# First Runge-Kutta stage reworked: cubic and linear parts written to separate PSUM slots, a four-way reduce, all four p rows summed at once

A Trainium2 kernel in raw Bass, reviewed for correctness before it was run.

## The reference

~~~python
import numpy as np
import jax
import jax.numpy as jnp
def _softmax(x, axis=-1):
    return jax.nn.softmax(x, axis=axis)
def _gelu(x):
    return jax.nn.gelu(x, approximate=True)
def _silu(x):
    return jax.nn.silu(x)
def _sigmoid(x):
    return jax.nn.sigmoid(x)
def _layernorm(x, axis=-1, eps=1e-05):
    m = jnp.mean(x, axis=axis, keepdims=True)
    v = jnp.var(x, axis=axis, keepdims=True)
    return (x - m) / jnp.sqrt(v + eps)
def _scatter_add(tgt, idx, src, axis=0):
    return tgt.at[idx].add(src)
def _segment_sum(src, seg, n):
    return jax.ops.segment_sum(src, seg, n)
kernel_name = 'mk_adaln_ffn_d1_seqx_r4_bbe53a'
def setup_inputs(seed: int=0):
    np.random.seed(seed)
    _w = jnp.asarray
    def _rec_inputs():
        import jax
        import jax.numpy as jnp
        _rk = jax.random.key(seed)
        x = 8.748e-05 + 1 * jax.random.normal(jax.random.fold_in(_rk, 1), (8, 256, 512), jnp.float32)
        _lenS = 256 - jax.random.randint(jax.random.fold_in(_rk, 7), (8,), 0, max(1, 256 // 4) + 1, jnp.int32)
        _lenS2 = 256 - jax.random.randint(jax.random.fold_in(_rk, 8), (8,), 0, max(1, 256 // 4) + 1, jnp.int32)
        cond_2048 = -9.80646e-05 + 1.00041 * jax.random.normal(jax.random.fold_in(_rk, 11), (8, 512), jnp.float32)
        return (x, cond_2048)
    x, cond_2048 = _rec_inputs()
    def _L0_cond_setup():
        import jax, jax.numpy as jnp
        import numpy as np
        DT = 0.01
        EPSILON = 0.08
        ALPHA = 0.7
        BETA = 0.8
        CLAMP = 20.0
        B, T, N = (64, 128, 512)
        def _derivative(q, p, drive, coupling, bias):
            i_couple = jnp.tanh(q) @ coupling.T
            dq = q - q ** 3 / 3.0 - p + drive + i_couple + bias
            dp = EPSILON * (q + ALPHA - BETA * p)
            return (dq, dp)
        def _rk4_step(q, p, drive, coupling, bias):
            dq1, dp1 = _derivative(q, p, drive, coupling, bias)
            dq2, dp2 = _derivative(q + 0.5 * DT * dq1, p + 0.5 * DT * dp1, drive, coupling, bias)
            dq3, dp3 = _derivative(q + 0.5 * DT * dq2, p + 0.5 * DT * dp2, drive, coupling, bias)
            dq4, dp4 = _derivative(q + DT * dq3, p + DT * dp3, drive, coupling, bias)
            q_next = q + DT / 6.0 * (dq1 + 2 * dq2 + 2 * dq3 + dq4)
            p_next = p + DT / 6.0 * (dp1 + 2 * dp2 + 2 * dp3 + dp4)
            q_next = jnp.clip(q_next, -CLAMP, CLAMP)
            p_next = jnp.clip(p_next, -CLAMP, CLAMP)
            return (q_next, p_next)
        key = jax.random.key(seed)
        k1, k2, k3, k4 = jax.random.split(key, 4)
        return {'q0': jax.random.normal(k1, (B, N), dtype=jnp.float32), 'p0': jax.random.normal(k2, (B, N), dtype=jnp.float32), 'input_drive_seq': jax.random.normal(k3, (B, T, N), dtype=jnp.float32), 'coupling': jax.random.normal(k4, (N, N), dtype=jnp.float32) * 0.01, 'bias': jnp.zeros((N,), dtype=jnp.float32)}
    _L0_cond_all = _L0_cond_setup()
    _L0_cond_in = {k: v for k, v in _L0_cond_all.items() if k in ('coupling', 'bias')}
    del _L0_cond_all
    def _L0_ffn_setup():
        import jax, jax.numpy as jnp
        import numpy as np
        _FP4_LUT = jnp.array([0.0, 0.5, 1.0, 1.5, 2.0, 3.0, 4.0, 6.0, -0.0, -0.5, -1.0, -1.5, -2.0, -3.0, -4.0, -6.0], dtype=jnp.float32)
        GROUP_SIZE = 128
        EPS = 1e-06
        def _dequant_fp4(packed_i32, scales_f16, group_size):
            out_f, in_p = packed_i32.shape
            w = packed_i32.astype(jnp.uint32)
            shifts = jnp.arange(8, dtype=jnp.uint32) * 4
            nib = w[:, :, None] >> shifts & jnp.uint32(15)
            vals = _FP4_LUT[nib.astype(jnp.int32)].reshape(out_f, in_p * 8)
            s = scales_f16.astype(jnp.float32).T
            s_full = jnp.repeat(s, group_size, axis=1)
            return vals * s_full
        key = jax.random.key(seed)
        k1, k2, k3, k4, k5 = jax.random.split(key, 5)
        B, S, H, I = (4, 512, 512, 1408)
        x = jax.random.normal(k1, (B, S, H), dtype=jnp.float32)
        gate_up_packed = jax.random.randint(k2, (2 * I, H // 8), 0, 2147483647, dtype=jnp.int32)
        gate_up_scales = jax.random.uniform(k3, (H // GROUP_SIZE, 2 * I), dtype=jnp.float32).astype(jnp.float16)
        down_packed = jax.random.randint(k4, (H, I // 8), 0, 2147483647, dtype=jnp.int32)
        down_scales = jax.random.uniform(k5, (I // GROUP_SIZE, H), dtype=jnp.float32).astype(jnp.float16)
        return {'x': x, 'gate_up_packed': gate_up_packed, 'gate_up_scales': gate_up_scales, 'down_packed': down_packed, 'down_scales': down_scales}
    _L0_ffn_all = _L0_ffn_setup()
    _L0_ffn_in = {k: v for k, v in _L0_ffn_all.items() if k in ('gate_up_packed', 'gate_up_scales', 'down_packed', 'down_scales')}
    del _L0_ffn_all
    return {'x': x, 'cond_2048': cond_2048, 'L0_cond_coupling': _L0_cond_in['coupling'], 'L0_cond_bias': _L0_cond_in['bias'], 'L0_ffn_gate_up_packed': _L0_ffn_in['gate_up_packed'], 'L0_ffn_gate_up_scales': _L0_ffn_in['gate_up_scales'], 'L0_ffn_down_packed': _L0_ffn_in['down_packed'], 'L0_ffn_down_scales': _L0_ffn_in['down_scales']}
def reference(x, cond_2048, L0_cond_coupling, L0_cond_bias, L0_ffn_gate_up_packed, L0_ffn_gate_up_scales, L0_ffn_down_packed, L0_ffn_down_scales):
    import jax
    import jax.numpy as jnp
    def _L0_cond_ref(q0, p0, input_drive_seq, coupling, bias):
        import jax, jax.numpy as jnp
        import numpy as np
        DT = 0.01
        EPSILON = 0.08
        ALPHA = 0.7
        BETA = 0.8
        CLAMP = 20.0
        B, T, N = (64, 128, 512)
        def _derivative(q, p, drive, coupling, bias):
            i_couple = jnp.tanh(q) @ coupling.T
            dq = q - q ** 3 / 3.0 - p + drive + i_couple + bias
            dp = EPSILON * (q + ALPHA - BETA * p)
            return (dq, dp)
        def _rk4_step(q, p, drive, coupling, bias):
            dq1, dp1 = _derivative(q, p, drive, coupling, bias)
            dq2, dp2 = _derivative(q + 0.5 * DT * dq1, p + 0.5 * DT * dp1, drive, coupling, bias)
            dq3, dp3 = _derivative(q + 0.5 * DT * dq2, p + 0.5 * DT * dp2, drive, coupling, bias)
            dq4, dp4 = _derivative(q + DT * dq3, p + DT * dp3, drive, coupling, bias)
            q_next = q + DT / 6.0 * (dq1 + 2 * dq2 + 2 * dq3 + dq4)
            p_next = p + DT / 6.0 * (dp1 + 2 * dp2 + 2 * dp3 + dp4)
            q_next = jnp.clip(q_next, -CLAMP, CLAMP)
            p_next = jnp.clip(p_next, -CLAMP, CLAMP)
            return (q_next, p_next)
        drive_tbn = jnp.swapaxes(input_drive_seq, 0, 1)
        def scan_fn(carry, drive):
            q, p = carry
            q, p = _rk4_step(q, p, drive, coupling, bias)
            return ((q, p), q)
        (_, _), q_trace_tbn = jax.lax.scan(scan_fn, (q0, p0), drive_tbn)
        return jnp.swapaxes(q_trace_tbn, 0, 1)
    def _L0_ffn_ref(x, gate_up_packed, gate_up_scales, down_packed, down_scales):
        import jax, jax.numpy as jnp
        import numpy as np
        _FP4_LUT = jnp.array([0.0, 0.5, 1.0, 1.5, 2.0, 3.0, 4.0, 6.0, -0.0, -0.5, -1.0, -1.5, -2.0, -3.0, -4.0, -6.0], dtype=jnp.float32)
        GROUP_SIZE = 128
        EPS = 1e-06
        def _dequant_fp4(packed_i32, scales_f16, group_size):
            out_f, in_p = packed_i32.shape
            w = packed_i32.astype(jnp.uint32)
            shifts = jnp.arange(8, dtype=jnp.uint32) * 4
            nib = w[:, :, None] >> shifts & jnp.uint32(15)
            vals = _FP4_LUT[nib.astype(jnp.int32)].reshape(out_f, in_p * 8)
            s = scales_f16.astype(jnp.float32).T
            s_full = jnp.repeat(s, group_size, axis=1)
            return vals * s_full
        I = gate_up_packed.shape[0] // 2
        w_gu = _dequant_fp4(gate_up_packed, gate_up_scales, GROUP_SIZE)
        w_down = _dequant_fp4(down_packed, down_scales, GROUP_SIZE)
        gate_up = jnp.einsum('bsh,oh->bso', x, w_gu)
        gate, up = (gate_up[..., :I], gate_up[..., I:])
        h = jax.nn.silu(gate) * up
        y = jnp.einsum('bsi,hi->bsh', h, w_down)
        rms = jnp.sqrt(jnp.mean(y * y, axis=-1, keepdims=True) + EPS)
        return y / rms
    x = x + _L0_ffn_ref(_L0_cond_ref(cond_2048, cond_2048, x, L0_cond_coupling, L0_cond_bias), L0_ffn_gate_up_packed, L0_ffn_gate_up_scales, L0_ffn_down_packed, L0_ffn_down_scales)
    return x
_drawn_inputs = setup_inputs
def setup_inputs(seed=0):
    import zlib
    import numpy as np
    out = dict(_drawn_inputs(seed))
    spreads = {'L0_cond_bias': (0.0, 0.1)}
    factors = {}
    for name, (base, spread) in spreads.items():
        noise = np.random.default_rng([zlib.crc32(name.encode()), seed]).standard_normal(out[name].shape)
        drawn = base * np.exp(spread * noise) if base else spread * noise
        out[name] = jnp.asarray(drawn.astype(out[name].dtype))
    for name, factor in factors.items():
        out[name] = (out[name] * factor).astype(out[name].dtype)
    return out
~~~

## The kernel before

This version passed the check below.

~~~python
from contextlib import ExitStack
import numpy as np
import concourse.bass as bass
from concourse import mybir
F32 = mybir.dt.float32
F16 = mybir.dt.float16
I32 = mybir.dt.int32
ALU = mybir.AluOpType
ACT = mybir.ActivationFunctionType
AX = mybir.AxisListType
B, T, N = 8, 256, 512
I = 1408
P = 128
KT = N // P
HC = KT // 2
HB = HC * B
STEPS = 16
BLOCKS = T // STEPS
STAGES = 4 * STEPS
HS = STEPS // 2
TOK = STEPS * B
UNITS = I // P
UW = 2 * KT * P + N
COPIES = 2
DT, EPSILON, ALPHA, BETA, CLAMP = 0.01, 0.08, 0.7, 0.8, 20.0
S = 65536.0
CH = DT / 2
AH = CH * EPSILON
COEF = [CH, 2 * CH, CH / 3]
STAGE_COEF = [0, 0, 1, 2]
assert COEF[1] == 2 * COEF[0]
MADE = [0, 2]
LOW_CUTS = [0, 704, 1376, 2048]
LOW_PIECES = len(LOW_CUTS) - 1
def linear_parts():
    r, p, q1, q2, q3, q4, one = np.eye(7)
    a, b = AH, BETA
    p2 = p + a * (q1 + ALPHA * one - b * p)
    p3 = p + a * (q2 + ALPHA * one - b * p2)
    p4 = p + 2 * a * (q3 + ALPHA * one - b * p3)
    p_next = (-p + p2 + 2 * p3 + p4 + a * (q4 + ALPHA * one - b * p4)) / 3
    return np.stack([q1 + CH * (r - p), q1 + CH * (r - p2), q1 + 2 * CH * (r - p3),
                     (-q1 + q2 + 2 * q3 + q4 + CH * (r - p4)) / 3, p_next])
BY_R, BY_P, BY_Q1, BY_Q2, BY_Q3, BY_Q4, BY_ONE = range(7)
P_SHIFT = ALPHA / BETA
def shifted_parts():
    linear = linear_parts()
    linear[:, BY_ONE] += linear[:, BY_P] * P_SHIFT
    linear[-1, BY_ONE] -= P_SHIFT
    assert abs(linear[-1, BY_ONE]) < 1e-12 and linear[-1, BY_R] == 0
    return linear
LINEAR = shifted_parts()
ROWS = len(LINEAR) - 1
SUM_R_PARTS = ROWS * KT
BY_OWN = [float(x) for x in LINEAR[-1]]
P_UNIT = BY_OWN[BY_Q4]
P_ALL = float(np.float32(LINEAR[0, BY_P] * P_UNIT))
def row_unit(i):
    at = np.float32(LINEAR[i, BY_P] * P_UNIT / P_ALL).view(np.int32)
    near = [float((at + np.int32(k)).view(np.float32)) for k in range(-4, 5)]
    qs = LINEAR[i, BY_Q1:BY_Q1 + i]
    return min(near, key=lambda unit: abs(sum(float(np.float32(x / unit)) * unit - x for x in qs)))
UNIT = [1.0] + [row_unit(i) for i in range(1, ROWS)]
BY = LINEAR[:-1] / np.array(UNIT)[:, None]
P_SUM = [1.0, BY_OWN[BY_P] / (BY_OWN[BY_Q3] / P_UNIT), 1.0, BY_OWN[BY_Q3] / P_UNIT]
assert abs(P_SUM[1] * P_SUM[3] * P_UNIT / BY_OWN[BY_Q1] - 1) < 2.0 ** -23
assert abs(P_SUM[3] * P_UNIT / BY_OWN[BY_Q2] - 1) < 2.0 ** -23
CUBE = [COEF[STAGE_COEF[i]] / (3 * S * S) for i in range(4)]
OWN = [COEF[STAGE_COEF[i]] + float(LINEAR[i, BY_Q1 + i]) for i in range(4)]
UNPACK_BUFS = 4
FP4_BITS = 2.0 ** 14
EPS = 1e-6
LOCALS = STEPS * 18
FFN_FIRST = 0
DOWN_PARTS = 4
OUT_CUTS = [0, 176, 344, 512]
OUT_PARTS = len(OUT_CUTS) - 1
class Schedule:
    def __init__(self):
        gate_ups = [(u, j) for u in range(UNITS) for j in range(2 * KT)]
        downs = [(u, j) for u in range(UNITS) for j in range(DOWN_PARTS)]
        products = len(gate_ups) + len(downs)
        assert len(gate_ups) == 2 * len(downs)
        def stage(n):
            return FFN_FIRST + n * STAGES // products
        gate_up_at = [stage(n + n // 2) for n in range(len(gate_ups))]
        done = [gate_up_at[(u + 1) * 2 * KT - 1] for u in range(UNITS)]
        self.silu = {s + 1: u for u, s in enumerate(done)}
        ready = []
        for s in done:
            ready.append(max([s + 2, *(x + 1 for x in ready[-1:])]))
            ready[-1] += (2 - ready[-1]) % 4
        self.h32 = {s: u for u, s in enumerate(ready)}
        lag = 0
        while any(stage(3 * (DOWN_PARTS * u + lag) + 2) < s for u, s in enumerate(ready)):
            lag += 1
        self.pe = {}
        for n, (u, j) in enumerate(downs):
            self.pe.setdefault(stage(3 * (n + lag) + 2), []).append(("down", u, j))
        for n, (u, j) in enumerate(gate_ups):
            self.pe.setdefault(gate_up_at[n], []).append(("gate_up", u, j))
        self.norm_sum = max(self.pe) + 1
        self.norm_root = self.norm_sum + 1
        taken = {s % STAGES for s in ready}
        free = [s for s in range(self.norm_sum + 3, 2 * STAGES) if s % 4 == 2 and s % STAGES not in taken]
        self.norm_out = {s: n for n, s in enumerate(free[:OUT_PARTS])}
        self.end = max(self.norm_out) + 1
SCHEDULE = Schedule()
assert UNITS % 2 == 1
class Signals:
    def __init__(self, new, tag, parity):
        self.parity = parity
        made = []
        def sem(name):
            made.append(new(f"{name}_{tag}"))
            return made[-1]
        self.q_ready = sem("q_ready")
        self.tanh_hi = sem("tanh_hi")
        self.tanh_32 = sem("tanh_32")
        self.tanh_lo = sem("tanh_lo")
        self.squared = sem("squared")
        self.first_half = sem("first_half")
        self.second_half = sem("second_half")
        self.local = sem("local")
        self.clipped = sem("clipped")
        self.other_cleared = sem("other_cleared")
        self.sum_r_ready = sem("sum_r_ready")
        self.drive_lo = sem("drive_lo")
        self.drive_hi = sem("drive_hi")
        self.gu_ready = sem("gu_ready")
        self.silu_ready = sem("silu_ready")
        self.h32_ready = sem("h32_ready")
        self.down_done = sem("down_done")
        self.sumsq_ready = sem("sumsq_ready")
        self.rinv_ready = sem("rinv_ready")
        self.out_ready = sem("out_ready")
        self.xres_in = sem("xres_in")
        self.osb_free = sem("osb_free")
        self.range = range(made[0].num, made[-1].num + 1)
        assert len(self.range) == len(made)
def program(nc, x, drive, cond_t, coupling_t, bias_t, packed, scales, out):
    ctx = ExitStack()
    def sb(name, shape, dt=F32):
        return ctx.enter_context(nc.sbuf_tensor(name, shape, dt))
    def sem(name):
        return ctx.enter_context(nc.semaphore(name))
    with ctx:
        coup = sb("coup", [P, KT, N])
        scaled = [sb("scaled", [P, KT, N]), coup]
        wscan = sb("wscan", [P, 3, 2, KT, N], F16)
        hist = [sb(f"hist{i}", [P, KT, STEPS, B]) for i in range(2)]
        q_raw = sb("q_raw", [P, KT, B])
        p_state = sb("p_state", [P, KT, B])
        p_part = [sb(f"p_part{i}", [P, KT, B]) for i in range(4)]
        th = [sb(f"th{i}", [P, KT, 2, B], F16) for i in range(2)]
        t32 = sb("t32", [P, KT, B])
        q_sq = sb("q_sq", [P, KT, B])
        q_cub = sb("q_cub", [P, KT, B])
        constant = sb("constant", [P, ROWS, KT])
        sum_r = sb("sum_r", [P, STEPS, ROWS, KT, B])
        with_p = sb("with_p", [P, ROWS, KT, B])
        with_q1 = [sb(f"with_q1_{i}", [P, KT, B]) for i in (1, 2, 3)]
        with_q2 = [sb(f"with_q2_{i}", [P, KT, B]) for i in (2, 3)]
        with_q3 = sb("with_q3", [P, KT, B])
        bias = sb("bias", [P, KT])
        dr = sb("dr", [P, STEPS, KT, B])
        wffn = sb("wffn", [P, UNITS, UW])
        raw = [sb(f"raw{i}", [P, UW], I32) for i in range(UNPACK_BUFS)]
        sc = sb("sc", [1, UNITS, UW], F16)
        ones = sb("ones", [1, P], F16)
        nib = [sb(f"nib{i}", [P, UW], I32) for i in range(2)]
        shift = sb("shift", [P, 1], I32)
        silu = [sb(f"silu{i}", [P, TOK]) for i in range(2)]
        h32 = [sb(f"h32_{i}", [P, TOK]) for i in range(2)]
        junk = sb("junk", [P, N])
        sumsq = sb("sumsq", [P, 1])
        meansq = sb("meansq", [P, 1])
        rinv = sb("rinv", [P, 1])
        mhalf = sb("mhalf", [P, 1])
        xres = sb("xres", [P, N])
        osb = sb("osb", [P, N])
        APART = 256
        scan_ps = ctx.enter_context(nc.psum_tensor("scan_ps", [P, 8 * APART], F32))
        gu_ps = [ctx.enter_context(nc.psum_tensor(f"gu_ps{i}", [P, 512], F32)) for i in range(2)]
        y_ps = [ctx.enter_context(nc.psum_tensor(f"y_ps{i}", [P, N], F32)) for i in range(2)]
        wide_prod, three = [], []
        for half in range(2):
            slots = scan_ps[:, half * 5 * APART:(half * 5 + 3) * APART].rearrange("p (k r) -> p k r", k=3)
            own = slots[:, :, 0:HB]
            wide_prod.append(slots[:, half:half + 2, 0:COPIES * HB].rearrange("p k (r e) -> p k r e", r=COPIES))
            three.append(own.rearrange("p k (c b) -> p c b k", b=B))
        middle = scan_ps[:, 2 * APART:8 * APART].rearrange("p (h r) -> p h r", h=2)
        local_ps = middle[:, :, 0:HB]
        q_stage = [middle[:, :, (4 + i) * HB:(5 + i) * HB] for i in range(3)]
        def flat(tile):
            return tile.rearrange("p k n -> p (k n)")
        def halves(tile):
            return tile.rearrange("p (h c) b -> p h (c b)", h=2)
        scan_in = sem("scan_in")
        loaded = sem("loaded")
        coup_in = sem("coup_in")
        raw_in = [sem(f"raw_in{i}") for i in range(UNPACK_BUFS)]
        iota_done = sem("iota_done")
        scales_in = sem("scales_in")
        ones_set = sem("ones_set")
        scales_wide = sem("scales_wide")
        setup_link = sem("setup_link")
        constants = sem("constants")
        coup_hi = sem("coup_hi")
        coup_low = sem("coup_low")
        sums_set = sem("sums_set")
        dq_w32 = sem("dq_w32")
        stored = sem("stored")
        signals = [Signals(sem, "even", 0), Signals(sem, "odd", 1)]
        def wait_unit(engine, name, f, g, u):
            if u >= 2:
                engine.wait_ge(name(f), u - 1)
            elif g:
                engine.wait_ge(name(g), UNITS - 1 + u)
        def gate_up(pe, f, g, u, j):
            b = (u + f.parity) % 2
            half, kt = divmod(j, KT)
            if j == 0:
                wait_unit(pe, lambda s: s.h32_ready, f, g, u)
            i = nc.tensor.matmul(gu_ps[b][:, half * P:(half + 1) * P], wffn[:, u, j * P:(j + 1) * P],
                                 hist[1 - f.parity][:, kt].rearrange("p t b -> p (t b)"),
                                 start=(kt == 0), stop=(kt == KT - 1))
            if j == 2 * KT - 1:
                i.then_inc(f.gu_ready, 1)
        def down(pe, f, u, j):
            b = (u + f.parity) % 2
            if j == 0:
                pe.wait_ge(f.h32_ready, u + 1)
            cols = slice(j * N // DOWN_PARTS, (j + 1) * N // DOWN_PARTS)
            i = nc.tensor.matmul(y_ps[f.parity][:, cols], h32[b][:, :], wffn[:, u, 2 * KT * P:][:, cols],
                                 start=(u == 0 and j == 0), stop=(u == UNITS - 1), skip_group_check=True)
            if j == DOWN_PARTS - 1:
                i.then_inc(f.down_done, 1)
        def ffn_silu(act, f, g, u):
            b = (u + f.parity) % 2
            act.wait_ge(f.gu_ready, u + 1)
            wait_unit(act, lambda s: s.h32_ready, f, g, u)
            nc.scalar.activation(silu[b][:, :], gu_ps[b][:, 0:P], ACT.Silu,
                                 scale=1.0 / S).then_inc(f.silu_ready, 1)
        def ffn_h32(dve, f, g, u):
            b = (u + f.parity) % 2
            dve.wait_ge(f.silu_ready, u + 1)
            wait_unit(dve, lambda s: s.down_done, f, g, u)
            nc.vector.scalar_tensor_tensor(h32[b][:, :], gu_ps[b][:, P:2 * P], 1.0 / S,
                                           silu[b][:, :], ALU.mult, ALU.mult).then_inc(f.h32_ready, 1)
        def norm_sum(act, f):
            act.wait_ge(f.down_done, UNITS)
            nc.scalar.activation(junk[:, :], y_ps[f.parity][:, :], ACT.Square,
                                 accum_out=sumsq[:, 0:1]).then_inc(f.sumsq_ready, 1)
        def norm_root(pool, f):
            pool.wait_ge(f.sumsq_ready, 1)
            nc.gpsimd.tensor_scalar(meansq[:, :], sumsq[:, :], 1.0 / N, EPS,
                                    ALU.mult, ALU.add).then_inc(f.rinv_ready, 1)
            pool.wait_ge(f.rinv_ready, 1)
            nc.gpsimd.tensor_tensor(rinv[:, :], meansq[:, :], mhalf[:, :], ALU.pow).then_inc(f.rinv_ready, 1)
        def norm_out(dve, f, n):
            if n == 0:
                dve.wait_ge(f.rinv_ready, 2)
                dve.wait_ge(f.xres_in, 16)
                dve.wait_ge(f.osb_free, 1)
            c = slice(OUT_CUTS[n], OUT_CUTS[n + 1])
            nc.vector.scalar_tensor_tensor(osb[:, c], y_ps[f.parity][:, c], rinv[:, 0:1], xres[:, c],
                                           ALU.mult, ALU.add).then_inc(f.out_ready, 1)
        def act_ffn(act, plan, f, g, s):
            if s in plan.silu:
                ffn_silu(act, f, g, plan.silu[s])
            if s == plan.norm_sum:
                norm_sum(act, f)
        def dve_ffn(dve, plan, f, g, s):
            if s in plan.h32:
                ffn_h32(dve, f, g, plan.h32[s])
            if s in plan.norm_out:
                norm_out(dve, f, plan.norm_out[s])
        def pe_ffn(pe, plan, f, g, s):
            for kind, u, j in plan.pe.get(s, []):
                if kind == "gate_up":
                    gate_up(pe, f, g, u, j)
                else:
                    down(pe, f, u, j)
        def sum_drive(n, half, done):
            row, c = divmod(n, KT)
            steps = slice(half * HS, (half + 1) * HS)
            nc.scalar.activation(sum_r[:, steps, row, c, :], dr[:, steps, c, :], ACT.Identity,
                                 bias=constant[:, row, c:c + 1],
                                 scale=float(BY[row, BY_R] * S)).then_inc(done, 1)
        def sp_store(sp, f, k):
            sp.wait_ge(f.out_ready, OUT_PARTS)
            sp.dma_start(x_rows(out, k), osb[:, :]).then_inc(stored, 16)
            sp.wait_ge(stored, 16)
            sp.sem_inc(stored, -16)
        def sp_residual(sp, f, k):
            sp.sem_inc(f.osb_free, 1)
            sp.dma_start(xres[:, :], x_rows(x, k)).then_inc(f.xres_in, 16)
        def x_rows(ap, k):
            return ap.rearrange("b (k t) n -> k t b n", t=STEPS)[k]
        with nc.Block() as block:
            @block.sync
            def _(sp):
                def load_unit(u):
                    b = u % UNPACK_BUFS
                    if u >= UNPACK_BUFS:
                        sp.wait_ge(dq_w32, u - UNPACK_BUFS + 1)
                    words = packed[u].unsqueeze(1)
                    sp.dma_start(raw[b][:, :], words.to_broadcast([P // 8, 8, UW])).then_inc(raw_in[b], 16)
                load_unit(0)
                sp.dma_start(q_raw[:, :, :], cond_t).then_inc(scan_in, 16)
                sp.dma_start(bias[:, :], bias_t).then_inc(scan_in, 16)
                for u in range(1, UNPACK_BUFS):
                    load_unit(u)
                for half in range(2):
                    sp.dma_start(dr[:, half * HS:(half + 1) * HS], drive[half]).then_inc(loaded, 16)
                load_unit(UNPACK_BUFS)
                sp.dma_start(coup[:, :, :], coupling_t).then_inc(coup_in, 16)
                for u in range(UNPACK_BUFS + 1, UNITS):
                    load_unit(u)
                sp.wait_ge(loaded, 32)
            @block.tensor
            def _(pe):
                pe.wait_ge(ones_set, 1)
                pe.wait_ge(scales_in, 16)
                for u in range(UNITS):
                    if u:
                        pe.wait_ge(dq_w32, u)
                    for n in range(UW // 512):
                        cols = slice(n * 512, (n + 1) * 512)
                        nc.tensor.matmul(scan_ps[:, cols], ones[0:1, :], sc[0:1, u, cols],
                                         start=True, stop=True).then_inc(scales_wide, 1)
            @block.gpsimd
            def _(pool):
                nc.gpsimd.memset(ones[0:1, :], 1.0).then_inc(ones_set, 1)
                nc.gpsimd.iota(shift[:, :], [[0, 1]], base=P - 1, channel_multiplier=-1).then_inc(iota_done, 1)
                nc.gpsimd.memset(mhalf[:, :], -0.5)
                for i, n in enumerate(MADE):
                    pool.wait_ge(coup_hi, 2 * (i + 1))
                    for piece in range(LOW_PIECES):
                        u = UNITS - LOW_PIECES * len(MADE) + LOW_PIECES * i + piece
                        pool.wait_ge(setup_link, 2 + 2 * (u + 1))
                        c = slice(LOW_CUTS[piece], LOW_CUTS[piece + 1])
                        nc.gpsimd.tensor_tensor(flat(wscan[:, n, 1])[:, c], flat(scaled[i][:, :, :])[:, c],
                                                flat(wscan[:, n, 0])[:, c], ALU.subtract).then_inc(coup_low, 1)
            @block.scalar
            def _(act):
                nc.scalar.dma_start(sc[0:1, :, :], scales.unsqueeze(0)).then_inc(scales_in, 16)
                nc.scalar.preload_act_table(ACT.Silu)
                act.wait_ge(loaded, 32)
                act.wait_ge(constants, ROWS)
                for n in range(SUM_R_PARTS):
                    sum_drive(n, 0, sums_set)
                act.wait_ge(coup_in, 16)
                for i, n in enumerate(MADE):
                    nc.scalar.activation(wscan[:, n, 0], coup[:, :, :], ACT.Copy,
                                         scale=COEF[n] * S).then_inc(coup_hi, 1)
                    nc.scalar.activation(scaled[i][:, :, :], coup[:, :, :], ACT.Copy,
                                         scale=COEF[n] * S).then_inc(coup_hi, 1)
                act.wait_ge(coup_hi, 1)
                nc.scalar.activation(wscan[:, 1, 0], wscan[:, 0, 0], ACT.Copy, scale=2.0)
                act.wait_ge(coup_low, LOW_PIECES)
                nc.scalar.activation(wscan[:, 1, 1], wscan[:, 0, 1], ACT.Copy, scale=2.0)
            @block.vector
            def _(dve):
                count = [0]
                def link(ins):
                    count[0] += 1
                    ins.then_inc(setup_link, 1)
                    dve.wait_ge(setup_link, count[0])
                dve.wait_ge(scan_in, 32)
                nc.vector.tensor_scalar(p_state[:, :, :], q_raw[:, :, :], -P_SHIFT, S / P_UNIT, ALU.add, ALU.mult)
                nc.vector.tensor_scalar(hist[1][:, :, STEPS - 1, :], q_raw[:, :, :], S, None, ALU.mult)
                for row in range(ROWS):
                    nc.vector.tensor_scalar(constant[:, row], bias[:, :], float(BY[row, BY_R] * S),
                                            float(BY[row, BY_ONE] * S), ALU.mult, ALU.add).then_inc(constants, 1)
                dve.wait_ge(constants, ROWS)
                dve.wait_ge(iota_done, 1)
                link(nc.vector.tensor_scalar(shift[:, :], shift[:, :], 7, 2, ALU.bitwise_and,
                                             ALU.logical_shift_left))
                link(nc.vector.tensor_copy(q_raw[:, :, :], hist[1][:, :, STEPS - 1, :]))
                def unpack(u):
                    b = u % UNPACK_BUFS
                    bits = nib[u % 2]
                    dve.wait_ge(raw_in[b], 16 * (u // UNPACK_BUFS + 1))
                    link(nc.vector.tensor_scalar(bits[:, :], raw[b][:, :], shift[:, 0:1], -(1 << 28),
                                                 ALU.logical_shift_left, ALU.bitwise_and))
                    link(nc.vector.tensor_scalar(bits[:, :], bits[:, :], 3, 0x8E000000 - (1 << 32),
                                                 ALU.arith_shift_right, ALU.bitwise_and))
                    fp4 = bits[:, :].bitcast(F16).rearrange("p (n two) -> p n two", two=2)[:, :, 1]
                    dve.wait_ge(scales_wide, UW // 512 * (u + 1))
                    nc.vector.scalar_tensor_tensor(wffn[:, u, :], fp4, FP4_BITS, scan_ps[:, 0:UW],
                                                   ALU.mult, ALU.mult).then_inc(dq_w32, 1)
                for u in range(UNITS):
                    unpack(u)
                dve.wait_ge(sums_set, SUM_R_PARTS)
                p_rows = p_state[:, :, :].unsqueeze(1).to_broadcast([P, ROWS, KT, B])
                nc.vector.scalar_tensor_tensor(with_p[:, :], p_rows, P_ALL, sum_r[:, 0], ALU.mult, ALU.add)
        def q_half(i, half):
            if i == 0:
                return q_raw[:, half * HC:(half + 1) * HC, :]
            return q_stage[i - 1][:, half].rearrange("p (c b) -> p c b", b=B)
        def jobs(now, before, ffn, rest, s):
            here = []
            if rest and STAGES + s < SCHEDULE.end:
                here.append((SCHEDULE, before, now, STAGES + s))
            if ffn:
                here.append((SCHEDULE, now, before if rest else None, s))
            return here
        def sp_block(sp, k, now, before, ffn, rest):
            if before:
                sp.wait_ge(before.sum_r_ready, 2 * SUM_R_PARTS)
            sp.dma_start(dr[:, 0:HS], drive[2 * k + 2]).then_inc(now.drive_lo, 16)
            if rest:
                sp_store(sp, before, k - 2)
            if ffn:
                sp_residual(sp, now, k - 1)
            sp.wait_ge(now.sum_r_ready, SUM_R_PARTS)
            sp.dma_start(dr[:, HS:STEPS], drive[2 * k + 3]).then_inc(now.drive_hi, 16)
        def pe_block(pe, now, before, ffn, rest):
            def couple(s, part, k_half, n_half, tanh_parts=2):
                w, t_in = STAGE_COEF[s % 4], th[s % 2]
                for c in range(HC):
                    for kt in range(k_half * HC, (k_half + 1) * HC):
                        cols = slice((n_half * HC + c) * P, (n_half * HC + c + 1) * P)
                        to = wide_prod[n_half][:, :, :, c * B:(c + 1) * B]
                        first = part == 1 and k_half == 0 and c == 0 and kt == 0
                        last = part == 0 and k_half == 1 and c == HC - 1 and kt == KT - 1
                        both = tanh_parts == 2
                        moving = t_in[:, kt, :, :].unsqueeze(2).to_broadcast([P, 2, COPIES, B])
                        i = nc.tensor.matmul(to if both else to[:, 0], wscan[:, w, part, kt, cols],
                                             moving if both else moving[:, 0],
                                             start=first, stop=last, skip_group_check=True)
                return i
            for s in range(STAGES):
                pe.wait_ge(now.tanh_hi, 2 * s + 1)
                couple(s, 1, 0, 0, 1)
                if s:
                    pe.wait_ge(now.q_ready, 2 * s)
                elif before:
                    pe.wait_ge(before.q_ready, 2 * STAGES)
                couple(s, 1, 0, 1, 1)
                pe.wait_ge(now.tanh_hi, 2 * s + 2)
                couple(s, 1, 1, 0, 1)
                pe.wait_ge(now.tanh_lo, 2 * s + 1)
                couple(s, 0, 0, 0)
                couple(s, 0, 0, 1)
                pe.wait_ge(now.tanh_lo, 2 * s + 2)
                couple(s, 0, 1, 0).then_inc(now.first_half, 1)
                couple(s, 1, 1, 1)
                couple(s, 0, 1, 1).then_inc(now.second_half, 1)
                if ffn and s == FFN_FIRST:
                    pe.wait_ge(before.clipped, STEPS)
                for job in jobs(now, before, ffn, rest, s):
                    pe_ffn(pe, *job)
        def act_block(act, now, before, ffn, rest):
            for s in range(STAGES):
                for half in range(2):
                    c = slice(half * HC, (half + 1) * HC)
                    q = q_half(s % 4, half)
                    if s:
                        act.wait_ge(now.q_ready, 2 * s - 1 + half)
                    elif before:
                        act.wait_ge(before.q_ready, 2 * STAGES - 1 + half)
                    nc.scalar.activation(th[s % 2][:, c, 0, :], q, ACT.Tanh,
                                         scale=1.0 / S).then_inc(now.tanh_hi, 1)
                    nc.scalar.activation(t32[:, c, :], q, ACT.Tanh,
                                         scale=1.0 / S).then_inc(now.tanh_32, 1)
                if s % 4:
                    nc.scalar.activation(halves(q_sq[:, :, :]), q_stage[s % 4 - 1], ACT.Square,
                                         scale=CUBE[s % 4] ** 0.5).then_inc(now.squared, 1)
                if s == 1 and before:
                    act.wait_ge(before.drive_hi, 16)
                if s == 2 * SUM_R_PARTS:
                    act.wait_ge(now.drive_lo, 16)
                if s < 2 * SUM_R_PARTS and s % 2 == 1:
                    sum_drive(s // 2, 1, now.sum_r_ready)
                if s >= 2 * SUM_R_PARTS and s % 2 == 0:
                    sum_drive(s // 2 - SUM_R_PARTS, 0, now.sum_r_ready)
                for job in jobs(now, before, ffn, rest, s):
                    act_ffn(act, *job)
        def dve_block(dve, now, before, ffn, rest):
            linear = [with_p[:, 0], with_q1[0][:, :, :], with_q2[0][:, :, :], with_q3[:, :, :]]
            count = [0]
            def local(ins):
                count[0] += 1
                ins.then_inc(now.local, 1)
                return count[0]
            def add(to, x, factor, base):
                return local(nc.vector.scalar_tensor_tensor(to, x, factor, base, ALU.mult, ALU.add))
            def low_part(s, half):
                c = slice(half * HC, (half + 1) * HC)
                dve.wait_ge(now.tanh_32, 2 * s + 1 + half)
                nc.vector.tensor_tensor(th[s % 2][:, c, 1, :], t32[:, c, :], th[s % 2][:, c, 0, :],
                                        ALU.subtract).then_inc(now.tanh_lo, 1)
            def square_first(q):
                return local(nc.vector.scalar_tensor_tensor(q_sq[:, :, :], q, CUBE[0], q, ALU.mult, ALU.mult))
            def cube_first(q):
                return local(nc.vector.scalar_tensor_tensor(q_cub[:, :, :], q_sq[:, :, :], OWN[0], q,
                                                            ALU.subtract, ALU.mult))
            def cube(s):
                i = s % 4
                dve.wait_ge(now.squared, s - s // 4)
                return local(nc.vector.scalar_tensor_tensor(halves(q_cub[:, :, :]), halves(q_sq[:, :, :]), OWN[i],
                                                            q_stage[i - 1], ALU.subtract, ALU.mult))
            def local_in(s):
                i = s % 4
                nc.vector.scalar_tensor_tensor(local_ps, halves(linear[i]), UNIT[i], halves(q_cub[:, :, :]),
                                               ALU.mult, ALU.subtract).then_inc(now.first_half, 1)
            def add_p(step, first, rows):
                p_rows = p_state[:, :, :].unsqueeze(1).to_broadcast([P, rows, KT, B])
                return add(with_p[:, first:first + rows], p_rows, P_ALL, sum_r[:, step % STEPS, first:first + rows])
            def add_q(to, row, column, q, base):
                return add(to[:, :, :], q, float(BY[row, column]), base)
            def add_staged(to, row, column, base):
                q = q_stage[column - BY_Q2]
                return add(halves(to[:, :, :]), q, float(BY[row, column]), halves(base[:, :, :]))
            def add_p_staged(i):
                return add(halves(p_part[i][:, :, :]), halves(p_part[i - 1][:, :, :]), P_SUM[i], q_stage[i - 1])
            def clip(to, signal):
                nc.vector.tensor_scalar(to, q_raw[:, :, :], -CLAMP * S, CLAMP * S, ALU.max, ALU.min).then_inc(signal, 1)
            def ffn_part(s):
                for job in jobs(now, before, ffn, rest, s):
                    dve_ffn(dve, *job)
            def finish(s):
                i = s % 4
                following = (i + 1) % 4
                dve.wait_ge(now.first_half, 2 * s + 2)
                nc.vector.tensor_reduce(q_half(following, 0), three[0], AX.X, ALU.add).then_inc(now.q_ready, 1)
                dve.wait_ge(now.second_half, s + 1)
                nc.vector.tensor_reduce(q_half(following, 1), three[1], AX.X, ALU.add).then_inc(now.q_ready, 1)
            for t in range(STEPS):
                q1 = hist[now.parity][:, :, t - 1, :] if t else hist[1 - now.parity][:, :, STEPS - 1, :]
                s = 4 * t
                if t == STEPS - 1 and before:
                    dve.wait_ge(now.other_cleared, 1)
                if t == 0 and before:
                    dve.wait_ge(before.local, LOCALS)
                if t == 0 and before:
                    dve.wait_ge(before.sum_r_ready, 2 * SUM_R_PARTS)
                if t == HS:
                    dve.wait_ge(now.sum_r_ready, SUM_R_PARTS)
                if t:
                    dve.wait_ge(now.local, count[0])
                add_p(t, 0, 3)
                if t == 1 and rest:
                    dve.wait_ge(before.gu_ready, UNITS)
                if t:
                    dve.wait_ge(now.q_ready, 2 * s)
                    clip(q1, now.clipped)
                elif before:
                    dve.wait_ge(before.q_ready, 2 * STAGES)
                    clip(q1, before.clipped)
                if t:
                    dve.wait_ge(now.clipped, t)
                elif before:
                    dve.wait_ge(before.clipped, STEPS)
                squared = square_first(q1)
                low_part(s, 0)
                low_part(s, 1)
                dve.wait_ge(now.local, squared)
                cubed = cube_first(q1)
                add_q(with_q1[0], 1, BY_Q1, q1, with_p[:, 1])
                dve.wait_ge(now.local, cubed)
                local_in(s)
                add_q(with_q1[1], 2, BY_Q1, q1, with_p[:, 2])
                finish(s)
                s = 4 * t + 1
                row3 = add_p(t, 3, 1)
                add(p_part[0][:, :, :], p_state[:, :, :], P_SUM[0], q1)
                dve.wait_ge(now.local, row3)
                add_q(with_q1[2], 3, BY_Q1, q1, with_p[:, 3])
                low_part(s, 0)
                low_part(s, 1)
                cubed = cube(s)
                add_staged(with_q2[0], 2, BY_Q2, with_q1[1])
                dve.wait_ge(now.local, cubed)
                local_in(s)
                add_staged(with_q2[1], 3, BY_Q2, with_q1[2])
                p2 = add_p_staged(1)
                finish(s)
                s = 4 * t + 2
                ffn_part(s)
                low_part(s, 0)
                low_part(s, 1)
                cubed = cube(s)
                dve.wait_ge(now.local, p2)
                add_p_staged(2)
                dve.wait_ge(now.local, cubed)
                local_in(s)
                p3 = add_staged(with_q3, 3, BY_Q3, with_q2[1])
                finish(s)
                s = 4 * t + 3
                low_part(s, 0)
                low_part(s, 1)
                cubed = cube(s)
                dve.wait_ge(now.local, p3)
                p4 = add_p_staged(3)
                dve.wait_ge(now.local, cubed)
                local_in(s)
                dve.wait_ge(now.local, p4)
                local(nc.vector.tensor_scalar(p_state[:, :, :], p_part[3][:, :, :],
                                              (-CLAMP - P_SHIFT) * S / P_UNIT, (CLAMP - P_SHIFT) * S / P_UNIT,
                                              ALU.max, ALU.min))
                finish(s)
            assert count[0] == LOCALS
        def pool_block(pool, now, before, ffn, rest):
            for s in range(STAGES):
                for plan, f, _, at in jobs(now, before, ffn, rest, s):
                    if at == plan.norm_root:
                        norm_root(pool, f)
            if before:
                pool.wait_ge(now.clipped, HS)
                pool.wait_ge(now.xres_in, 16)
                pool.wait_ge(now.down_done, 2)
                pool.wait_ge(now.drive_lo, 16)
                if rest:
                    pool.wait_ge(before.out_ready, OUT_PARTS)
                nc.gpsimd.sem_clear(before.range)
                pool.sem_inc(now.other_cleared, 1)
        def sp_tail(sp, now, before):
            sp_store(sp, before, BLOCKS - 2)
            sp_residual(sp, now, BLOCKS - 1)
            sp_store(sp, now, BLOCKS - 1)
            sp.wait_ge(before.drive_hi, 16)
        def pe_tail(pe, now, before):
            for s in range(STAGES, SCHEDULE.end):
                pe_ffn(pe, SCHEDULE, before, now, s)
            pe.wait_ge(before.clipped, STEPS)
            for s in range(SCHEDULE.end):
                pe_ffn(pe, SCHEDULE, now, before, s)
        def act_tail(act, now, before):
            for s in range(STAGES, SCHEDULE.end):
                act_ffn(act, SCHEDULE, before, now, s)
            for s in range(SCHEDULE.end):
                act_ffn(act, SCHEDULE, now, before, s)
        def dve_tail(dve, now, before):
            dve.wait_ge(before.q_ready, 2 * STAGES)
            nc.vector.tensor_scalar(hist[before.parity][:, :, STEPS - 1, :], q_raw[:, :, :], -CLAMP * S, CLAMP * S,
                                    ALU.max, ALU.min).then_inc(before.clipped, 1)
            for s in range(STAGES, SCHEDULE.end):
                dve_ffn(dve, SCHEDULE, before, now, s)
            for s in range(SCHEDULE.end):
                dve_ffn(dve, SCHEDULE, now, before, s)
        def pool_tail(pool, now, before):
            norm_root(pool, before)
            norm_root(pool, now)
        even, odd = signals
        with nc.Block() as block:
            @block.sync
            def _(sp):
                sp_block(sp, 0, even, None, ffn=False, rest=False)
                sp_block(sp, 1, odd, even, ffn=True, rest=False)
                for pair in range(1, BLOCKS // 2):
                    sp_block(sp, 2 * pair, even, odd, ffn=True, rest=True)
                    sp_block(sp, 2 * pair + 1, odd, even, ffn=True, rest=True)
                sp_tail(sp, even, odd)
            @block.tensor
            def _(pe):
                pe_block(pe, even, None, ffn=False, rest=False)
                pe_block(pe, odd, even, ffn=True, rest=False)
                for _ in range(1, BLOCKS // 2):
                    pe_block(pe, even, odd, ffn=True, rest=True)
                    pe_block(pe, odd, even, ffn=True, rest=True)
                pe_tail(pe, even, odd)
            @block.scalar
            def _(act):
                act_block(act, even, None, ffn=False, rest=False)
                act_block(act, odd, even, ffn=True, rest=False)
                for _ in range(1, BLOCKS // 2):
                    act_block(act, even, odd, ffn=True, rest=True)
                    act_block(act, odd, even, ffn=True, rest=True)
                act_tail(act, even, odd)
            @block.vector
            def _(dve):
                dve_block(dve, even, None, ffn=False, rest=False)
                dve_block(dve, odd, even, ffn=True, rest=False)
                for _ in range(1, BLOCKS // 2):
                    dve_block(dve, even, odd, ffn=True, rest=True)
                    dve_block(dve, odd, even, ffn=True, rest=True)
                dve_tail(dve, even, odd)
            @block.gpsimd
            def _(pool):
                pool_block(pool, even, None, ffn=False, rest=False)
                pool_block(pool, odd, even, ffn=True, rest=False)
                for _ in range(1, BLOCKS // 2):
                    pool_block(pool, even, odd, ffn=True, rest=True)
                    pool_block(pool, odd, even, ffn=True, rest=True)
                pool_tail(pool, even, odd)
def kernel(x, cond_2048, L0_cond_coupling, L0_cond_bias, L0_ffn_gate_up_packed, L0_ffn_gate_up_scales,
           L0_ffn_down_packed, L0_ffn_down_scales):
    import concourse.bacc as bacc
    from concourse.bass_utils import run_bass_kernel_spmd
    x = np.asarray(x)
    drive = x.reshape(B, 2 * BLOCKS, HS, KT, P).transpose(1, 4, 2, 3, 0)
    drive = np.concatenate([drive, drive[-2:]])
    gu = np.asarray(L0_ffn_gate_up_packed).reshape(2, UNITS, P, KT, P // 8).transpose(1, 4, 0, 3, 2)
    dn = np.asarray(L0_ffn_down_packed).reshape(N, UNITS, P // 8).transpose(1, 2, 0)
    packed = np.concatenate([gu.reshape(UNITS, P // 8, 2 * KT * P), dn], axis=2)
    gus = np.asarray(L0_ffn_gate_up_scales).reshape(KT, 2, UNITS, P).transpose(2, 1, 0, 3)
    scales = np.concatenate([gus.reshape(UNITS, 2 * KT * P), np.asarray(L0_ffn_down_scales)], axis=1)
    arrays = {
        "x": x,
        "drive": drive,
        "cond_t": np.asarray(cond_2048).reshape(B, KT, P).transpose(2, 1, 0),
        "coupling_t": np.asarray(L0_cond_coupling).reshape(N, KT, P).transpose(2, 1, 0),
        "bias_t": np.asarray(L0_cond_bias).reshape(KT, P).T,
        "packed": packed,
        "scales": scales,
    }
    arrays = {name: np.ascontiguousarray(a) for name, a in arrays.items()}
    nc = bacc.Bacc("TRN2", target_bir_lowering=False, num_devices=1)
    args = [nc.dram_tensor(name, a.shape, mybir.dt.from_np(a.dtype), kind="ExternalInput").ap()
            for name, a in arrays.items()]
    out = nc.dram_tensor("out", (B, T, N), F32, kind="ExternalOutput").ap()
    program(nc, *args, out)
    r = run_bass_kernel_spmd(nc, [arrays], core_ids=[0])
    return r.results[0]["out"]
~~~

## The change

The change shortens the serial Vector-engine chain at the start of each time step. The square is taken from the unclipped `q_raw` and limited afterwards with a `max`, so it no longer waits for the clip. The linear part and the cubic part go to PSUM as two independent instructions, and the stage-0 reduce adds four slots instead of three. The fourth row of `with_p` joins the first three in one instruction, and `cube_first` no longer counts in `local`; together these bring a step down from 18 counted Vector instructions to 16.

~~~diff
--- before.py
+++ after.py
@@ -65,13 +65,14 @@
 P_SUM = [1.0, BY_OWN[BY_P] / (BY_OWN[BY_Q3] / P_UNIT), 1.0, BY_OWN[BY_Q3] / P_UNIT]
 assert abs(P_SUM[1] * P_SUM[3] * P_UNIT / BY_OWN[BY_Q1] - 1) < 2.0 ** -23
 assert abs(P_SUM[3] * P_UNIT / BY_OWN[BY_Q2] - 1) < 2.0 ** -23
 CUBE = [COEF[STAGE_COEF[i]] / (3 * S * S) for i in range(4)]
+UNLIMITED = 1e20
 OWN = [COEF[STAGE_COEF[i]] + float(LINEAR[i, BY_Q1 + i]) for i in range(4)]
 UNPACK_BUFS = 4
 FP4_BITS = 2.0 ** 14
 EPS = 1e-6
-LOCALS = STEPS * 18
+LOCALS = STEPS * 16
 FFN_FIRST = 0
 DOWN_PARTS = 4
 OUT_CUTS = [0, 176, 344, 512]
 OUT_PARTS = len(OUT_CUTS) - 1
@@ -182,21 +183,25 @@
         APART = 256
         scan_ps = ctx.enter_context(nc.psum_tensor("scan_ps", [P, 8 * APART], F32))
         gu_ps = [ctx.enter_context(nc.psum_tensor(f"gu_ps{i}", [P, 512], F32)) for i in range(2)]
         y_ps = [ctx.enter_context(nc.psum_tensor(f"y_ps{i}", [P, N], F32)) for i in range(2)]
-        wide_prod, three = [], []
+        wide_prod, three, four = [], [], []
         for half in range(2):
-            slots = scan_ps[:, half * 5 * APART:(half * 5 + 3) * APART].rearrange("p (k r) -> p k r", k=3)
-            own = slots[:, :, 0:HB]
-            wide_prod.append(slots[:, half:half + 2, 0:COPIES * HB].rearrange("p k (r e) -> p k r e", r=COPIES))
-            three.append(own.rearrange("p k (c b) -> p c b k", b=B))
+            slots = scan_ps[:, half * 4 * APART:(half + 1) * 4 * APART].rearrange("p (k r) -> p k r", k=4)
+            own = slots[:, :, 0:HB].rearrange("p k (c b) -> p c b k", b=B)
+            wide_prod.append(slots[:, 2 * half:2 * half + 2, 0:COPIES * HB].rearrange("p k (r e) -> p k r e", r=COPIES))
+            three.append(own[:, :, :, half:half + 3])
+            four.append(own)
         middle = scan_ps[:, 2 * APART:8 * APART].rearrange("p (h r) -> p h r", h=2)
         local_ps = middle[:, :, 0:HB]
+        linear_ps = scan_ps[:, 3 * APART:5 * APART].rearrange("p (h r) -> p h r", h=2)[:, :, 0:HB]
         q_stage = [middle[:, :, (4 + i) * HB:(5 + i) * HB] for i in range(3)]
         def flat(tile):
             return tile.rearrange("p k n -> p (k n)")
         def halves(tile):
             return tile.rearrange("p (h c) b -> p h (c b)", h=2)
+        def quarters(tile):
+            return tile.rearrange("p (h c) b -> p h c b", h=2)
         scan_in = sem("scan_in")
         loaded = sem("loaded")
         coup_in = sem("coup_in")
         raw_in = [sem(f"raw_in{i}") for i in range(UNPACK_BUFS)]
@@ -479,9 +484,9 @@
                     sum_drive(s // 2 - SUM_R_PARTS, 0, now.sum_r_ready)
                 for job in jobs(now, before, ffn, rest, s):
                     act_ffn(act, *job)
         def dve_block(dve, now, before, ffn, rest):
-            linear = [with_p[:, 0], with_q1[0][:, :, :], with_q2[0][:, :, :], with_q3[:, :, :]]
+            linear = [None, with_q1[0][:, :, :], with_q2[0][:, :, :], with_q3[:, :, :]]
             count = [0]
             def local(ins):
                 count[0] += 1
                 ins.then_inc(now.local, 1)
@@ -492,13 +497,19 @@
                 c = slice(half * HC, (half + 1) * HC)
                 dve.wait_ge(now.tanh_32, 2 * s + 1 + half)
                 nc.vector.tensor_tensor(th[s % 2][:, c, 1, :], t32[:, c, :], th[s % 2][:, c, 0, :],
                                         ALU.subtract).then_inc(now.tanh_lo, 1)
-            def square_first(q):
-                return local(nc.vector.scalar_tensor_tensor(q_sq[:, :, :], q, CUBE[0], q, ALU.mult, ALU.mult))
-            def cube_first(q):
-                return local(nc.vector.scalar_tensor_tensor(q_cub[:, :, :], q_sq[:, :, :], OWN[0], q,
-                                                            ALU.subtract, ALU.mult))
+            def square_first():
+                return local(nc.vector.scalar_tensor_tensor(q_sq[:, :, :], q_raw[:, :, :], -CUBE[0], q_raw[:, :, :],
+                                                            ALU.mult, ALU.mult))
+            def cube_first(q, limit):
+                nc.vector.scalar_tensor_tensor(local_ps.rearrange("p h (c b) -> p h c b", b=B),
+                                               quarters(q_sq[:, :, :]), -CUBE[0] * limit ** 2, quarters(q),
+                                               ALU.max, ALU.mult).then_inc(now.first_half, 1)
+            def linear_first(q):
+                nc.vector.scalar_tensor_tensor(linear_ps.rearrange("p h (c b) -> p h c b", b=B),
+                                               quarters(q), OWN[0], quarters(with_p[:, 0]),
+                                               ALU.mult, ALU.add).then_inc(now.first_half, 1)
             def cube(s):
                 i = s % 4
                 dve.wait_ge(now.squared, s - s // 4)
                 return local(nc.vector.scalar_tensor_tensor(halves(q_cub[:, :, :]), halves(q_sq[:, :, :]), OWN[i],
@@ -524,12 +535,13 @@
                     dve_ffn(dve, *job)
             def finish(s):
                 i = s % 4
                 following = (i + 1) % 4
-                dve.wait_ge(now.first_half, 2 * s + 2)
-                nc.vector.tensor_reduce(q_half(following, 0), three[0], AX.X, ALU.add).then_inc(now.q_ready, 1)
+                slots = three if i else four
+                dve.wait_ge(now.first_half, 2 * s + 2 + s // 4 + 1)
+                nc.vector.tensor_reduce(q_half(following, 0), slots[0], AX.X, ALU.add).then_inc(now.q_ready, 1)
                 dve.wait_ge(now.second_half, s + 1)
-                nc.vector.tensor_reduce(q_half(following, 1), three[1], AX.X, ALU.add).then_inc(now.q_ready, 1)
+                nc.vector.tensor_reduce(q_half(following, 1), slots[1], AX.X, ALU.add).then_inc(now.q_ready, 1)
             for t in range(STEPS):
                 q1 = hist[now.parity][:, :, t - 1, :] if t else hist[1 - now.parity][:, :, STEPS - 1, :]
                 s = 4 * t
                 if t == STEPS - 1 and before:
@@ -541,35 +553,33 @@
                 if t == HS:
                     dve.wait_ge(now.sum_r_ready, SUM_R_PARTS)
                 if t:
                     dve.wait_ge(now.local, count[0])
-                add_p(t, 0, 3)
+                rows = add_p(t, 0, 4)
                 if t == 1 and rest:
                     dve.wait_ge(before.gu_ready, UNITS)
                 if t:
                     dve.wait_ge(now.q_ready, 2 * s)
                     clip(q1, now.clipped)
                 elif before:
                     dve.wait_ge(before.q_ready, 2 * STAGES)
                     clip(q1, before.clipped)
+                low_part(s, 0)
+                squared = square_first()
+                low_part(s, 1)
                 if t:
                     dve.wait_ge(now.clipped, t)
                 elif before:
                     dve.wait_ge(before.clipped, STEPS)
-                squared = square_first(q1)
-                low_part(s, 0)
-                low_part(s, 1)
+                dve.wait_ge(now.local, rows)
+                linear_first(q1)
                 dve.wait_ge(now.local, squared)
-                cubed = cube_first(q1)
+                cube_first(q1, CLAMP * S if t or before else UNLIMITED)
                 add_q(with_q1[0], 1, BY_Q1, q1, with_p[:, 1])
-                dve.wait_ge(now.local, cubed)
-                local_in(s)
                 add_q(with_q1[1], 2, BY_Q1, q1, with_p[:, 2])
                 finish(s)
                 s = 4 * t + 1
-                row3 = add_p(t, 3, 1)
                 add(p_part[0][:, :, :], p_state[:, :, :], P_SUM[0], q1)
-                dve.wait_ge(now.local, row3)
                 add_q(with_q1[2], 3, BY_Q1, q1, with_p[:, 3])
                 low_part(s, 0)
                 low_part(s, 1)
                 cubed = cube(s)
~~~

## The check

The check is the build for the chip, then a run in the instruction-level simulator with its race detector on. The run must end, and the outputs must be finite and agree with the reference within bounds. The ways it can end:

A. it passes
B. a data race: two accesses to the same memory (SBUF, PSUM or DRAM) that nothing orders, a PSUM bank conflict among them
C. a semaphore race: a wait that different increments can meet, or an increment or clear that is not ordered with a wait and can change what the wait sees
D. deadlock or hang: instructions wait on each other for ever, whether the build finds the cycle, the simulator stops, or the run times out
E. NaN or inf turns up in an output or on the way
F. wrong values: finite, but they differ from the reference by more than the check allows
G. a read of memory that was never written or still holds another tile's data, or an access out of bounds
H. the build refuses the kernel: no space, an operand or instruction that the hardware rules do not allow, or a check of the builder such as low-precision accumulation
I. the chip stops the program with an error

## The review, before the run

**PSUM layout.** A slot is 256 fp32 columns, two slots to a bank.
- `wide_prod` still covers slots 0–1 and 6–7 (banks 0 and 3), and `three` still covers 0–2 and 5–7.
- `local_ps` is slots 2 and 5. `linear_ps` is slots 3 and 4, columns 0–15. `q_stage` sits at columns 64–111 of slots 2 and 5, so nothing overlaps.
- PE writes only banks 0 and 3, so the new writes to banks 1 and 2 do not meet it.
- ACT reads `q_stage` in banks 1 and 2. Its stage-3 reads end before `squared`, which `cube` waits for.
- In stage 0, ACT reads `q_raw` in SBUF.
- The second `four` reduce uses banks 2 and 3 while ACT reads half 0 in bank 1. This is safe.

**`first_half` counts.** Stage 0 now gives three increments (linear, cube, PE); the other stages give two. The total through stage s is 2s+2+s//4+1, as `finish` waits. Checked: s=0 gives 3, s=1 gives 5, s=4 gives 9+3=12. PE cannot add its next increment before this `finish`.

**`local` counts.** Stages 0 to 3 give 4+6+3+3=16, so `LOCALS = STEPS * 16` and the assert hold. Waiting for `rows` while `square_first` is also outstanding repeats the old `row3` pattern.

**Stage-0 dependences.**
- `square_first` reads `q_raw` after the `q_ready` wait. In the first block the setup copy has put the scaled state there.
- `linear_first` waits for `clipped` and `rows`; `cube_first` waits for `squared`.
- Neither counts in `local`, but `finish` waits for both through `first_half`. That protects the next writes of `with_p[:, 0]` and `local_ps`, and ACT's stage-1 write of `q_sq`.
- `q_raw` is rewritten in stage 3, after `squared`, `clipped` and `tanh_32` have been observed.
- `linear_ps` is rewritten only after a later `q_ready` wait covers its reduce.

**Row 3.** `sum_r` for all four rows is ready at t=0 and t=HS through `sum_r_ready`. `with_p[:, 3]` is read in stage 1, after `rows` was observed. Its rewrite waits for `local, count[0]`.

**Least trusted ordering.** Removing `dve.wait_ge(now.local, row3)` also removes the wait that covered `with_q1[1]`. Stage 1 reads it in `add_staged(with_q2[0], 2, BY_Q2, with_q1[1])` before the `cubed` wait.
- A chain remains: the stage-0 reduces follow that write on the same engine and raise `q_ready`. ACT waits for it and raises `tanh_32`, and `low_part` waits for that before the read.
- This needs a later Vector completion to imply an earlier one. The passing setup already relies on that: `hist[1]` is written with no increment, then read by the `q_raw` copy after `dve.wait_ge(constants, ROWS)`.

**Operand shapes.** The two new instructions use [P,2,2,8] views.
- The PSUM output folds to 2×16, `quarters(q)` folds to 4×8, and the contiguous operands fold flat. Each alone fits two free dimensions.
- `add_p` already passes three-free-dimension views. A builder that folds dimensions only jointly, with a two-dimension limit, would refuse the new pair; this is the remaining build doubt.
- All inputs are in SBUF and start at partition 0.

**Numerics.** `max(-C·q_raw², -C·limit²)·q1` equals -C·q1³ after clipping. With limit 20·S the bound is about -0.667. In the first step `UNLIMITED` gives about -3.9e27, finite in fp32, and the reference does not clip the initial state. `OWN[0]·q1 + with_p[:, 0]` supplies the rest, since `UNIT[0]` is 1. The extra rounding is about one ulp per step. Later stages get a positive `q_sq` from ACT's Square.

**Progress.** ACT's tanh needs only `q_raw`, so moving `low_part` ahead of the `clipped` wait closes no cycle.

Chances: A 0.84, B 0.05, C 0.01, D 0.01, E 0.005, F 0.02, G 0.005, H 0.055, I 0.005.

Forecast: A

## The result

The version passed the check. It also gave the right result on a Trainium2 chip.

## Why

The check passed and the chip gave the right result. What follows is read from the code; none of the slips named was run.

**PSUM.** Slots are 256 fp32 columns, two per 2 KiB bank. PE writes slots 0–1 and 6–7, so banks 0 and 3. `linear_ps` is `scan_ps[:, 3 * APART:5 * APART]`, slots 3 and 4, in banks 1 and 2. The Vector engine can therefore write it while PE is still accumulating. Placed in slots 1 and 6, it would have shared banks with PE.

The split also suits the two reduces. `four[1]` covers slots 4–7, so banks 2 and 3, while ACT may already read the first half of `q_stage[0]` in bank 1. Had the second half's linear part been in slot 3, that reduce would have met ACT in bank 1.

**`first_half`.** Stage 0 now adds three: linear, cube and PE. The wait is `2 * s + 2 + s // 4 + 1`, which gives 3 at s=0, 5 at s=1 and 12 at s=4. At s=63 it gives 144, and 64·2+16 is 144. With the old formula, the two Vector increments alone would have met the first wait, and the reduce could have read PE's unfinished sums.

**`local`.** The four stages count 4, 6, 3 and 3, so 16, as `LOCALS = STEPS * 16` says. A wrong constant would have tripped `assert count[0] == LOCALS`.

**Uncounted instructions.** `linear_first` and `cube_first` do not count in `local`; the old `cube_first` did. `finish` waits for both before the first reduce raises `q_ready`. ACT waits for `q_ready` before its stage-1 Square rewrites `q_sq`, so `cube_first` has finished reading it. The wait in `finish` also covers the read of `with_p[:, 0]`.

**`q_raw` as a new input.** `square_first` reads it after the `q_ready` wait. In the first block the setup copy has filled it with the scaled state. Stage 3 rewrites it long after `dve.wait_ge(now.local, squared)`.

**Row 3.** `add_p(t, 0, 4)` stands below the `sum_r_ready` waits at t=0 and t=HS. Those counts cover all 16 row and column parts, row 3 included; in the first block, t=0 rests on the setup's `sums_set` wait instead. The read of `with_p[:, 3]` in stage 1 follows the `rows` wait. The next rewrite follows `dve.wait_ge(now.local, count[0])`.

**`with_q1[1]`.** It is the step's fourth `local` increment. Its reader `add_staged(with_q2[0], 2, BY_Q2, with_q1[1])` now stands behind a `local` wait for only 2. The remaining order runs from the later reduces through `q_ready`, ACT's tanh and `tanh_32` to `low_part`'s wait, and likewise through ACT's Square and `squared` to the wait in `cube`. That needs in-order completion on the Vector engine. The earlier, passing version already relied on this between the uncounted write of `hist[1]` and the copy after `dve.wait_ge(constants, ROWS)`. The race detector accepted it here too.

**Numbers.** `max(-C·q_raw², -C·limit²)·q1` is the cubic term of the clipped state, with a bound of about -0.667. `linear_first` adds `OWN[0]·q1 + with_p[:, 0]`, and `UNIT[0]` is 1. In the first step the state is unclipped, as in the reference. `UNLIMITED` turns into about -3.9e27, finite in fp32; 1e30 would have overflowed fp32. Keeping the `CLAMP` limit there would change the term only for a starting value beyond 20.

**Not settled.** How the builder folds the four-dimensional `quarters` operands is not shown, only that it accepted them. The margin of error in the comparison is not printed, nor whether any state came near the clamp, so the limited branch may not have been exercised.

## On a chip

The chip result was right, but the result as stated does not say over how many runs, and two hazards here depend on timing. The Trainium skill's "VectorE: DVE Perf Modes" says a same-engine read after write can be stale without a semaphore, and its "PSUM — Partial Sum Buffer" says colliding accesses to one bank and quadrant give wrong data; by the code, the first is closed for `with_q1[1]` by the chains through `q_ready` and ACT (`tanh_32` and `squared`), and the second by the bank split together with the semaphore order against ACT's reads of `q_stage`.

## The review in hindsight

The forecast was right. The deciding step was counting `first_half` with real numbers ("s=0 gives 3, s=1 gives 5, s=4 gives 9+3=12") together with the slot map that keeps `linear_ps` out of PE's banks. The 9 is the total through stage 3, 3+2+2+2, and the next stage 0 adds 3. Worked from the code, the wait at s=4 is 2·4+2+1+1=12, which agrees.

The review also found the one ordering that really became thinner, the read of `with_q1[1]` after the `row3` wait went away. It closed it with a chain and a precedent in the passing setup.

Two weaknesses remain. The remark that the operands fold to two free dimensions rested on no printed rule; the build's acceptance settled that the operands are allowed, not the argument. And for row 3 only the read after write of `sum_r` was followed. The other direction, ACT rewriting `sum_r` after the row is read, was left out; it is safe, since the read merely moved earlier in the step.

## What to carry to other kernels

When an instruction stops counting in one semaphore and starts counting in another, recount both over every stage, and check that each buffer it reads is still released by some wait. When a wait is deleted, look for every value it covered by being cumulative, not only the one it names. When a partial sum gets its own PSUM slot, place it by bank: the Trainium skill's "PSUM — Partial Sum Buffer" makes bank and quadrant, not address, the unit of conflict, so check both its writer and the wider read that later sweeps it.
